# Moving the adjacency transposes, the attention matmuls and the first scoring steps earlier in the group pipeline of `phase_aggregate`

A Trainium2 kernel in raw Bass, reviewed for correctness before it was run.

## The reference

~~~python
import numpy as np
import jax
import jax.numpy as jnp
def _softmax(x, axis=-1):
    return jax.nn.softmax(x, axis=axis)
def _gelu(x):
    return jax.nn.gelu(x, approximate=True)
def _silu(x):
    return jax.nn.silu(x)
def _sigmoid(x):
    return jax.nn.sigmoid(x)
def _layernorm(x, axis=-1, eps=1e-05):
    m = jnp.mean(x, axis=axis, keepdims=True)
    v = jnp.var(x, axis=axis, keepdims=True)
    return (x - m) / jnp.sqrt(v + eps)
def _scatter_add(tgt, idx, src, axis=0):
    return tgt.at[idx].add(src)
def _segment_sum(src, seg, n):
    return jax.ops.segment_sum(src, seg, n)
kernel_name = 'mk_gnn_ffn_d1_gnn_r64_79c2c3'
def setup_inputs(seed: int=0):
    np.random.seed(seed)
    _w = jnp.asarray
    def _rec_inputs():
        import jax
        import jax.numpy as jnp
        _gk = jax.random.key(seed)
        x = -8.776e-05 + 1 * jax.random.normal(jax.random.fold_in(_gk, 1), (20000, 256), jnp.float32)
        src = jax.random.randint(jax.random.fold_in(_gk, 2), (10000,), 0, 20000, jnp.int32)
        dst = jax.random.randint(jax.random.fold_in(_gk, 3), (10000,), 0, 20000, jnp.int32)
        _o = jnp.argsort(dst, stable=True)
        src = src[_o]
        dst = dst[_o]
        return (x, src, dst)
    x, src, dst = _rec_inputs()
    def _L0_gnn_setup():
        import jax, jax.numpy as jnp
        import numpy as np
        N = 20000
        E = 5000
        IN = 256
        HID = 512
        OUT = 256
        H = 4
        C1 = HID // 2 // H
        NEG_SLOPE = 0.2
        def gat_conv(x, src, dst, W, a_s, a_d, b, heads, ch):
            h = (x @ W).reshape(-1, heads, ch)
            al_s = jnp.einsum('nhc,hc->nh', h, a_s)
            al_d = jnp.einsum('nhc,hc->nh', h, a_d)
            e = jax.nn.leaky_relu(al_s[src] + al_d[dst], NEG_SLOPE)
            m = jax.ops.segment_max(e, dst, num_segments=N)
            ex = jnp.exp(e - m[dst])
            denom = jax.ops.segment_sum(ex, dst, num_segments=N)
            alpha = ex / denom[dst]
            out = jax.ops.segment_sum(alpha[:, :, None] * h[src], dst, num_segments=N)
            return out.reshape(-1, heads * ch) + b
        key = jax.random.key(seed)
        ks = jax.random.split(key, 10)
        s = 0.1
        return {'x': jax.random.normal(ks[0], (N, IN), jnp.float32), 'edge_index': jax.random.randint(ks[1], (2, E), 0, N, dtype=jnp.int64), 'W1': jax.random.normal(ks[2], (IN, H * C1), jnp.float32) * s, 'att_src1': jax.random.normal(ks[3], (H, C1), jnp.float32) * s, 'att_dst1': jax.random.normal(ks[4], (H, C1), jnp.float32) * s, 'b1': jax.random.normal(ks[5], (H * C1,), jnp.float32) * s, 'W2': jax.random.normal(ks[6], (H * C1, OUT), jnp.float32) * s, 'att_src2': jax.random.normal(ks[7], (1, OUT), jnp.float32) * s, 'att_dst2': jax.random.normal(ks[8], (1, OUT), jnp.float32) * s, 'b2': jax.random.normal(ks[9], (OUT,), jnp.float32) * s}
    _L0_gnn_all = _L0_gnn_setup()
    _L0_gnn_in = {k: v for k, v in _L0_gnn_all.items() if k in ('W1', 'att_src1', 'att_dst1', 'b1', 'W2', 'att_src2', 'att_dst2', 'b2')}
    del _L0_gnn_all
    def _L0_ffn_setup():
        import jax, jax.numpy as jnp
        import numpy as np
        BN_EPS = 0.001
        def _bn(h, g, b, m, v):
            return g * (h - m) * jax.lax.rsqrt(v + BN_EPS) + b
        key = jax.random.key(seed)
        ks = jax.random.split(key, 8)
        B, F, Df = (256, 64, 256)
        E, H, D = (8, 256, 256)
        s1 = 1.0 / np.sqrt(Df)
        s2 = 1.0 / np.sqrt(H)
        return {'x': jax.random.normal(ks[0], (B, F, Df), jnp.float32), 'Wr': jax.random.normal(ks[1], (Df, E), jnp.float32) * s1, 'br': jnp.zeros((E,), jnp.float32), 'W1': jax.random.normal(ks[2], (E, Df, H), jnp.float32) * s1, 'b1': jnp.zeros((E, H), jnp.float32), 'g1': jnp.ones((E, H), jnp.float32), 'be1': jnp.zeros((E, H), jnp.float32), 'm1': jnp.zeros((E, H), jnp.float32), 'v1': jnp.ones((E, H), jnp.float32), 'W2': jax.random.normal(ks[3], (E, H, H), jnp.float32) * s2, 'b2': jnp.zeros((E, H), jnp.float32), 'g2': jnp.ones((E, H), jnp.float32), 'be2': jnp.zeros((E, H), jnp.float32), 'm2': jnp.zeros((E, H), jnp.float32), 'v2': jnp.ones((E, H), jnp.float32), 'Wo': jax.random.normal(ks[4], (E, H, D), jnp.float32) * s2, 'bo': jnp.zeros((E, D), jnp.float32)}
    _L0_ffn_all = _L0_ffn_setup()
    _L0_ffn_in = {k: v for k, v in _L0_ffn_all.items() if k in ('Wr', 'br', 'W1', 'b1', 'g1', 'be1', 'm1', 'v1', 'W2', 'b2', 'g2', 'be2', 'm2', 'v2', 'Wo', 'bo')}
    del _L0_ffn_all
    return {'x': x, 'src': src, 'dst': dst, 'L0_gnn_W1': _L0_gnn_in['W1'], 'L0_gnn_att_src1': _L0_gnn_in['att_src1'], 'L0_gnn_att_dst1': _L0_gnn_in['att_dst1'], 'L0_gnn_b1': _L0_gnn_in['b1'], 'L0_gnn_W2': _L0_gnn_in['W2'], 'L0_gnn_att_src2': _L0_gnn_in['att_src2'], 'L0_gnn_att_dst2': _L0_gnn_in['att_dst2'], 'L0_gnn_b2': _L0_gnn_in['b2'], 'L0_ffn_Wr': _L0_ffn_in['Wr'], 'L0_ffn_br': _L0_ffn_in['br'], 'L0_ffn_W1': _L0_ffn_in['W1'], 'L0_ffn_b1': _L0_ffn_in['b1'], 'L0_ffn_g1': _L0_ffn_in['g1'], 'L0_ffn_be1': _L0_ffn_in['be1'], 'L0_ffn_m1': _L0_ffn_in['m1'], 'L0_ffn_v1': _L0_ffn_in['v1'], 'L0_ffn_W2': _L0_ffn_in['W2'], 'L0_ffn_b2': _L0_ffn_in['b2'], 'L0_ffn_g2': _L0_ffn_in['g2'], 'L0_ffn_be2': _L0_ffn_in['be2'], 'L0_ffn_m2': _L0_ffn_in['m2'], 'L0_ffn_v2': _L0_ffn_in['v2'], 'L0_ffn_Wo': _L0_ffn_in['Wo'], 'L0_ffn_bo': _L0_ffn_in['bo']}
def reference(x, src, dst, L0_gnn_W1, L0_gnn_att_src1, L0_gnn_att_dst1, L0_gnn_b1, L0_gnn_W2, L0_gnn_att_src2, L0_gnn_att_dst2, L0_gnn_b2, L0_ffn_Wr, L0_ffn_br, L0_ffn_W1, L0_ffn_b1, L0_ffn_g1, L0_ffn_be1, L0_ffn_m1, L0_ffn_v1, L0_ffn_W2, L0_ffn_b2, L0_ffn_g2, L0_ffn_be2, L0_ffn_m2, L0_ffn_v2, L0_ffn_Wo, L0_ffn_bo):
    import jax
    import jax.numpy as jnp
    def _L0_gnn_ref(x, edge_index, W1, att_src1, att_dst1, b1, W2, att_src2, att_dst2, b2):
        import jax, jax.numpy as jnp
        import numpy as np
        N = 20000
        E = 5000
        IN = 256
        HID = 512
        OUT = 256
        H = 4
        C1 = HID // 2 // H
        NEG_SLOPE = 0.2
        def gat_conv(x, src, dst, W, a_s, a_d, b, heads, ch):
            h = (x @ W).reshape(-1, heads, ch)
            al_s = jnp.einsum('nhc,hc->nh', h, a_s)
            al_d = jnp.einsum('nhc,hc->nh', h, a_d)
            e = jax.nn.leaky_relu(al_s[src] + al_d[dst], NEG_SLOPE)
            m = jax.ops.segment_max(e, dst, num_segments=N)
            ex = jnp.exp(e - m[dst])
            denom = jax.ops.segment_sum(ex, dst, num_segments=N)
            alpha = ex / denom[dst]
            out = jax.ops.segment_sum(alpha[:, :, None] * h[src], dst, num_segments=N)
            return out.reshape(-1, heads * ch) + b
        loop = jnp.arange(N, dtype=edge_index.dtype)
        src = jnp.concatenate([edge_index[0], loop])
        dst = jnp.concatenate([edge_index[1], loop])
        h1 = jax.nn.relu(gat_conv(x, src, dst, W1, att_src1, att_dst1, b1, H, C1))
        return gat_conv(h1, src, dst, W2, att_src2, att_dst2, b2, 1, OUT)
    def _L0_ffn_ref(x, Wr, br, W1, b1, g1, be1, m1, v1, W2, b2, g2, be2, m2, v2, Wo, bo):
        import jax, jax.numpy as jnp
        import numpy as np
        BN_EPS = 0.001
        def _bn(h, g, b, m, v):
            return g * (h - m) * jax.lax.rsqrt(v + BN_EPS) + b
        feat = jnp.mean(x, axis=0)
        w = jax.nn.softmax(feat @ Wr + br, axis=-1)
        h = jnp.einsum('bfd,edh->bfeh', x, W1) + b1
        h = jax.nn.relu(_bn(h, g1, be1, m1, v1))
        h = jnp.einsum('bfeh,ehk->bfek', h, W2) + b2
        h = jax.nn.relu(_bn(h, g2, be2, m2, v2))
        y = jnp.einsum('bfeh,ehd->bfed', h, Wo) + bo
        return jnp.einsum('bfed,fe->bfd', y, w)
    edge_index = jnp.stack([src, dst])
    x = x + _L0_gnn_ref(_layernorm(x, axis=-1), edge_index, L0_gnn_W1, L0_gnn_att_src1, L0_gnn_att_dst1, L0_gnn_b1, L0_gnn_W2, L0_gnn_att_src2, L0_gnn_att_dst2, L0_gnn_b2)
    x = x + _L0_ffn_ref(_layernorm(x, axis=-1)[None], L0_ffn_Wr, L0_ffn_br, L0_ffn_W1, L0_ffn_b1, L0_ffn_g1, L0_ffn_be1, L0_ffn_m1, L0_ffn_v1, L0_ffn_W2, L0_ffn_b2, L0_ffn_g2, L0_ffn_be2, L0_ffn_m2, L0_ffn_v2, L0_ffn_Wo, L0_ffn_bo)[0]
    return x
_drawn_inputs = setup_inputs
def setup_inputs(seed=0):
    import zlib
    import numpy as np
    out = dict(_drawn_inputs(seed))
    spreads = {'L0_ffn_br': (0.0, 0.497),
     'L0_ffn_b1': (0.0, 0.63),
     'L0_ffn_g1': (1.0, 0.6),
     'L0_ffn_be1': (0.0, 0.648),
     'L0_ffn_m1': (0.0, 0.644),
     'L0_ffn_v1': (1.0, 0.6),
     'L0_ffn_b2': (0.0, 0.446),
     'L0_ffn_g2': (1.0, 0.589),
     'L0_ffn_be2': (0.0, 0.471),
     'L0_ffn_m2': (0.0, 0.454),
     'L0_ffn_v2': (1.0, 0.6),
     'L0_ffn_bo': (0.0, 0.328)}
    factors = {}
    for name, (base, spread) in spreads.items():
        noise = np.random.default_rng([zlib.crc32(name.encode()), seed]).standard_normal(out[name].shape)
        drawn = base * np.exp(spread * noise) if base else spread * noise
        out[name] = jnp.asarray(drawn.astype(out[name].dtype))
    for name, factor in factors.items():
        out[name] = (out[name] * factor).astype(out[name].dtype)
    return out
~~~

## The kernel before

This version passed the check below.

Parts that the change does not touch are left out, as marked.

~~~python
import numpy as np
import concourse.bass as bass
from concourse import mybir
from contextlib import ExitStack
F32 = mybir.dt.float32
F32R = mybir.dt.float32r
BF16 = mybir.dt.bfloat16
I32 = mybir.dt.int32
ALU = mybir.AluOpType
ACT = mybir.ActivationFunctionType
AX = mybir.AxisListType
P = 128
LN_EPS = 1e-5
BN_EPS = 1e-3
SLOPE = 0.2
BIG = 3e38
NOWHERE = 1 << 20
TILE = 128
GROUP = 8
SUPER = 4
def ring(eng, count, front, back, slots=2):
    front(0, 0, 0)
# ... lines 23 to 61 left out
def gnn_ffn(nc, x, src, dst, W1, as1, ad1, b1, W2, as2, ad2, b2, Wr, br,
            fW1, fb1, g1, be1, m1, v1, fW2, fb2, g2, be2, m2, v2, Wo, bo, out):
    N, D = x.shape
    E = src.shape[0]
    HEADS, CH = as1.shape
    HID = HEADS * CH
    NE, _, FH = fW1.shape
    KD = D // P
    KH = FH // P
    SROWS = P * SUPER
    NSUPER = -(-N // SROWS)
    TAIL = N - (NSUPER - 1) * SROWS
    NT = NSUPER * SROWS // TILE
    NG = NT // GROUP
    NPAD = NT * TILE
    EROWS = 125
    ECOLS = E // EROWS
# ... lines 79 to 82 left out
    def dram(name, shape, dt=F32):
        return nc.dram_tensor(name, shape, dt, kind="Internal").ap()
# ... lines 85 to 90 left out
    def sem(name, ctx=top):
        return ctx.enter_context(nc.semaphore(name))
    def sb(ctx, name, shape, dt=F32):
        return ctx.enter_context(nc.sbuf_tensor(name, shape, dt))
    def ps(ctx, name, shape, dt=F32):
        return ctx.enter_context(nc.psum_tensor(name, shape, dt))
# ... lines 97 to 127 left out
def phase_edges_and_layer1(v):
    nc, sem, sb, ps = v["nc"], v["sem"], v["sb"], v["ps"]
    N, D, E, HEADS, CH, HID, NE, FH = (v[n] for n in ("N", "D", "E", "HEADS", "CH", "HID", "NE", "FH"))
    KD, KH, NSUPER, TAIL, NT, EROWS, ECOLS, NPAD = (v[n] for n in ("KD", "KH", "NSUPER", "TAIL", "NT", "EROWS", "ECOLS", "NPAD"))
# ... lines 132 to 137 left out
    HCOLS = W1COLS
    with ExitStack() as ctx:
        S = lambda name: sem("a_" + name, ctx)
# ... lines 141 to 159 left out
        KHID = HID // P
# ... lines 161 to 403 left out
def phase_edge_by_edge(v, layer):
    nc, sem, sb = v["nc"], v["sem"], v["sb"]
    E, NT = v["E"], v["NT"]
    H = v["HEADS"] if layer == 1 else 1
    F = v["HID"] if layer == 1 else v["D"]
    COLS = v["W1COLS"] if layer == 1 else v["W2COLS"]
    C = F // H
# ... lines 411 to 413 left out
    with ExitStack() as ctx:
        S = lambda name: sem(f"s{layer}_" + name, ctx)
        T = lambda name, shape, dt=F32: sb(ctx, f"s{layer}_" + name, shape, dt)
# ... lines 417 to 446 left out
                with sp.Fori(0, E) as e:
                    s = sp.value_load(edges[0:1, bass.ds(e, 1), 0], min_val=0, max_val=v["N"] - 1)
                    d = sp.value_load(edges[0:1, bass.ds(e, 1), 1], min_val=0, max_val=v["N"] - 1)
                    sp.dma_start(src_row[:], saved[bass.ds(s, 1), 0:COLS]).then_inc(rows_loaded, 16)
                    sp.dma_start(row[:], table[bass.ds(d, 1), :]).then_inc(rows_loaded, 16)
                    sp.dma_start(st[:], state[bass.ds(d, 1), 0:2 * H].rearrange("p (s h) -> p s h", s=2)).then_inc(rows_loaded, 16)
                    sp.wait_ge(row_ready, e + 1)
                    sp.dma_start(table[bass.ds(d, 1), :], row[:]).then_inc(rows_stored, 16)
                    sp.dma_start(state[bass.ds(d, 1), 0:2 * H].rearrange("p (s h) -> p s h", s=2), st[:]).then_inc(rows_stored, 16)
                    sp.wait_ge(rows_stored, 32 * e + 32)
                    sp.sem_inc(passed, 1)
        @block.scalar
        def _(act):
            with act.If(act.value_load(bad_i[0:1, 0:1], min_val=0, max_val=1) > 0):
                with act.Fori(0, E) as e:
                    act.wait_ge(df_ready, e + 1)
                    nc.scalar.activation(ex[:], df[:], ACT.Exp).then_inc(ex_ready, 1)
        @block.vector
        def _(dve):
            with dve.If(dve.value_load(bad_i[0:1, 0:1], min_val=0, max_val=1) > 0):
                init = Chain(dve, dve_chain, 1)
                with dve.Fori(0, NT) as t:
                    init.round(t)
                    dve.wait_ge(parts_loaded, 16 * t + 16)
                    init.link(nc.vector.tensor_tensor(first[:, 0], parts[:, 0], parts[:, 1], ALU.add))
                    nc.vector.scalar_tensor_tensor(out=first[:, 0], in0=first[:, 0], scalar=SLOPE, in1=first[:, 0],
                                                   op0=ALU.mult, op1=ALU.max)
                    nc.vector.memset(first[:, 1], 1.0).then_inc(first_ready, 1)
                chain = Chain(dve, dve_edge, 9)
                with dve.Fori(0, E) as e:
                    chain.round(e)
                    heads = lambda t: t[:, 0:F].rearrange("p (h c) -> p h c", h=H)
                    wide = lambda t: t.unsqueeze(2).broadcast_to([1, H, C])
                    dve.wait_ge(rows_loaded, 48 * e + 48)
                    chain.link(nc.vector.tensor_tensor(score[:], src_row[:, F:F + H], row[:, F + H:F + 2 * H], ALU.add))
                    chain.link(nc.vector.scalar_tensor_tensor(out=score[:], in0=score[:], scalar=SLOPE, in1=score[:],
                                                              op0=ALU.mult, op1=ALU.max))
                    chain.link(nc.vector.tensor_tensor(top[:], st[:, 0], score[:], ALU.max))
                    nc.vector.tensor_tensor(df[:, 0], st[:, 0], top[:], ALU.subtract)
                    nc.vector.tensor_tensor(df[:, 1], score[:], top[:], ALU.subtract).then_inc(df_ready, 1)
                    dve.wait_ge(ex_ready, e + 1)
                    chain.link(nc.vector.tensor_tensor(w[:, 0], st[:, 1], ex[:, 0], ALU.mult))
                    chain.link(nc.vector.tensor_tensor(st[:, 1], w[:, 0], ex[:, 1], ALU.add))
                    chain.link(nc.vector.tensor_scalar(st[:, 0], top[:], 1.0, None, ALU.mult))
                    chain.link(nc.vector.reciprocal(inv[:], st[:, 1]))
                    nc.vector.tensor_tensor(w[:, 0], w[:, 0], inv[:], ALU.mult)
                    chain.link(nc.vector.tensor_tensor(w[:, 1], ex[:, 1], inv[:], ALU.mult))
                    nc.vector.tensor_tensor(heads(add), heads(src_row), wide(w[:, 1]), ALU.mult)
                    chain.link(nc.vector.tensor_tensor(heads(row), heads(row), wide(w[:, 0]), ALU.mult))
                    nc.vector.tensor_tensor(row[:, 0:F], row[:, 0:F], add[:], ALU.add).then_inc(row_ready, 1)
                    chain.close()
def phase_aggregate(v, layer):
    nc, sem, sb, ps = v["nc"], v["sem"], v["sb"], v["ps"]
    N, D, NG = (v[n] for n in ("N", "D", "NG"))
    H = v["HEADS"] if layer == 1 else 1
    F = v["HID"] if layer == 1 else D
    COLS = v["W1COLS"] if layer == 1 else v["W2COLS"]
    C = F // H
    table = v["h1_table"] if layer == 1 else v["h2_table"]
    ident, iota_row, windows, place = v["ident"], v["iota_row"], v["windows"], v["place"]
    KF = F // P
    R = GROUP * H
    ROWS = GROUP * TILE
    SLOTS = 3
    OC = v["W2COLS"] if layer == 1 else D
    AD, ROW, MAX, NEW, SUM = 0, 2 * R, 2 * R + 2 * P, 3 * R + 2 * P, 4 * R + 2 * P
    assert SUM + 2 * R <= 512
    with ExitStack() as ctx:
        S = lambda name: sem(f"g{layer}_" + name, ctx)
        T = lambda name, shape, dt=F32: sb(ctx, f"g{layer}_" + name, shape, dt)
        sources = [T(f"sources{b}", [P, GROUP], I32) for b in range(SLOTS)]
        gat = [T(f"gat{b}", [P, GROUP, COLS]) for b in range(SLOTS)]
        own = [T(f"own{b}", [P, GROUP, COLS]) for b in range(SLOTS)]
        sel = [T(f"sel{b}", [P, GROUP, TILE]) for b in range(SLOTS)]
        selT = T("selT", [P, GROUP, P])
        ad = T("ad", [P, GROUP, 2, H])
        sc = T("sc", [P, 2, GROUP, H])
        rep = T("rep", [P, GROUP, H])
        rows_t = T("rows_t", [R, 2, P])
        news = T("news", [R, P + 1])
        pen = T("pen", [R, P + 1])
        run = T("run", [R, P])
        back_t = T("back_t", [R, P])
        mx = T("mx", [P, GROUP, H])
        df = T("df", [P, 2, GROUP, H])
        ex = [T(f"ex{b}", [P, GROUP, 2, H]) for b in range(SLOTS)]
        w = [T(f"w{b}", [P, 2, GROUP, H]) for b in range(SLOTS)]
        res = [T(f"res{b}", [P, GROUP, OC]) for b in range(SLOTS)]
        bad_far = T("bad_far", [P, 1])
        if layer == 2:
            part = [T(f"part{q}", [P, F]) for q in range(2)]
        else:
            agg = [T(f"agg{q}", [P, F]) for q in range(2)]
            aggT = [T(f"aggT{q}", [P, KF, P]) for q in range(2)]
        selp = ps(ctx, f"g{layer}_selp", [P, GROUP, P])
        small = ps(ctx, f"g{layer}_small", [P, 512])
        SUMS = 2 if layer == 1 else GROUP
        if layer == 1:
            sump = [ps(ctx, f"g1_sump{q}", [P, 512]) for q in range(SUMS)]
            aggp = [ps(ctx, f"g1_aggp{q}", [P, 512]) for q in range(2)]
            outp = ps(ctx, "g1_outp", [P, 512])
            sum_of = lambda u: sump[u % SUMS][:, 0:F]
        else:
            sump = ps(ctx, "g2_sump", [P, SUMS, F])
            sum_of = lambda u: sump[:, u, :]
        gathered = [S(f"gathered{b}") for b in range(SLOTS)]
        own_loaded = [S(f"own_loaded{b}") for b in range(SLOTS)]
        res_stored = [S(f"res_stored{b}") for b in range(SLOTS)]
        place_ready, sel_ready, selp_ready, selT_ready, ad_ready = (
            S(n) for n in ("place_ready", "sel_ready", "selp_ready", "selT_ready", "ad_ready"))
        sc_ready, rows_ready, runs_ready, max_ready, df_ready, exp_ready, msg_ready = (
            S(n) for n in ("sc_ready", "rows_ready", "runs_ready", "max_ready", "df_ready", "exp_ready", "msg_ready"))
        wsum_ready, w_ready = S("wsum_ready"), S("w_ready")
        sums_ready, agg_ready, dve_chain, tile_chain = (S(n) for n in ("sums_ready", "agg_ready", "dve_chain", "tile_chain"))
        if layer == 1:
            aggp_ready, aggT_ready, outp_ready, out_taken = (S(n) for n in ("aggp_ready", "aggT_ready", "outp_ready", "out_taken"))
        else:
            xb_ready = S("xb_ready")
        pool_chain, bad_ready = S("pool_chain"), S("bad_ready")
        block = ctx.enter_context(nc.Block())
        def tile_rows(table, g, rows=ROWS):
            return table[bass.ds(g * ROWS, rows), :].rearrange("(j p) d -> p j d", p=P)
        def groups(eng, select, weigh, tile, after=0):
            def body(g, b, k):
                for u in range(GROUP + after):
                    tile(g, b, k, u)
                    if u < GROUP and not (isinstance(g, int) and g + 1 >= NG):
                        weigh(g + 1, (b + 1) % SLOTS, k + (b + 1) // SLOTS, u)
                    if u < GROUP and not (isinstance(g, int) and g + 2 >= NG):
                        select(g + 2, (b + 2) % SLOTS, u)
            for u in range(GROUP):
                select(0, 0, u)
            for u in range(GROUP):
                weigh(0, 0, 0, u)
                select(1, 1, u)
            turns = (NG - 2) // SLOTS
            for g in range(SLOTS):
                body(g, g, 0)
            if turns > 1:
                with eng.Fori(1, turns) as k:
                    for b in range(SLOTS):
                        body(SLOTS * k + b, b, k)
            for g in range(SLOTS * turns, NG):
                body(g, g % SLOTS, g // SLOTS)
        @block.sync
        def _(sp):
            def load(g, b, k):
                wait_count(sp, agg_ready, (g - 2) * GROUP)
                sp.dma_start(own[b][:], tile_rows(table, g)).then_inc(own_loaded[b], 16)
                if layer == 2:
                    if not (isinstance(g, int) and g < SLOTS):
                        sp.wait_ge(res_stored[b], 16 * k)
                    if isinstance(g, int) and g == NG - 1:
                        full = (N - g * ROWS) // P
                        rest = N - g * ROWS - full * P
                        sp.dma_start(res[b][:, 0:full], tile_rows(v["x"], g, full * P)).then_inc(own_loaded[b], 16)
                        sp.dma_start(res[b][0:rest, full], v["x"][N - rest:N, :]).then_inc(own_loaded[b], 16)
                    else:
                        sp.dma_start(res[b][:], tile_rows(v["x"], g)).then_inc(own_loaded[b], 16)
            def store(g, b, k):
                if layer == 1:
                    sp.wait_ge(out_taken, (g + 1) * GROUP)
                    sp.dma_start(tile_rows(v["h2_table"], g), res[b][:]).then_inc(res_stored[b], 16)
                else:
                    sp.wait_ge(agg_ready, (g + 1) * GROUP)
                    sp.dma_start(tile_rows(v["x2_table"], g), res[b][:]).then_inc(res_stored[b], 16)
            ring(sp, NG, load, stores_later(store, NG, SLOTS), SLOTS)
            for b in range(SLOTS):
                sp.wait_ge(res_stored[b], 16 * ((NG - b + SLOTS - 1) // SLOTS))
        own_dmas = 1 if layer == 1 else 2
        def own_count(g, k):
            more = 1 if layer == 2 and isinstance(g, int) and g == NG - 1 else 0
            return 16 * own_dmas * k + 16 * (own_dmas + more)
        @block.gpsimd
        def _(pool):
            nc.gpsimd.memset(news[:], 1.0).then_inc(place_ready, 1)
            def gather(g, b, k):
                wait_count(pool, sums_ready, (g - 2) * GROUP)
                nc.gpsimd.tensor_copy(sources[b][:], windows[:, bass.ds(g * GROUP, GROUP), 0]).then_inc(pool_chain, 1)
                hold(pool, pool_chain, g + 1, v["waits_passed"])
                for j in range(GROUP):
                    pool.indirect_dma_start(gat[b][:, j, :], None, table,
                                            bass.IndirectOffsetOnAxis(ap=sources[b][:, j:j + 1], axis=0)).then_inc(gathered[b], 16)
            def residual(g, b, k):
                if layer == 2:
                    pool.wait_ge(own_loaded[b], own_count(g, k))
                    nc.gpsimd.tensor_tensor(res[b][:], res[b][:], v["b2_row"][:].unsqueeze(1).broadcast_to([P, GROUP, D]),
                                            ALU.add).then_inc(xb_ready, 1)
            ring(pool, NG, gather, residual, SLOTS)
        @block.scalar
        def _(act):
            def select(g, b, u):
                if u == 7:
                    act.wait_ge(selp_ready, g + 1)
                    wait_count(act, ad_ready, g)
                    for q in range(2):
                        ins = nc.scalar.activation(selT[:, q * 4:q * 4 + 4, :], selp[:, q * 4:q * 4 + 4, :], ACT.Copy)
                    ins.then_inc(selT_ready, 1)
            def weigh(g, b, k, u):
                if u == 3:
                    act.wait_ge(df_ready, g + 1)
                    nc.scalar.activation(ex[b][:].rearrange("p j s h -> p s j h"), df[:], ACT.Exp).then_inc(exp_ready, 1)
            def tile(g, b, k, u):
                if layer == 2:
                    return
                n = g * GROUP + u
                if 1 <= u <= GROUP:
                    act.wait_ge(aggp_ready, n)
                    for c in range(KF):
                        ins = nc.scalar.activation(aggT[(u - 1) % 2][:, c, :], aggp[(u - 1) % 2][:, c * P:(c + 1) * P], ACT.Relu,
                                                   bias=v["b1_col"][:, c:c + 1])
                    ins.then_inc(aggT_ready, 1)
                if u >= 2:
                    act.wait_ge(outp_ready, n - 1)
                    if u == 2 and not (isinstance(g, int) and g < SLOTS):
                        act.wait_ge(res_stored[b], 16 * k)
                    nc.scalar.activation(res[b][:, u - 2, :], outp[:, 0:OC], ACT.Copy).then_inc(out_taken, 1)
            groups(act, select, weigh, tile, 2)
        @block.vector
        def _(dve):
            nc.vector.tensor_scalar(bad_far[:], v["bad"][:], float(NOWHERE), None, ALU.mult).then_inc(bad_ready, 1)
            dve.wait_ge(bad_ready, 1)
            nc.vector.scalar_tensor_tensor(out=place[:], in0=windows[:, :, 1], scalar=bad_far[:, 0:1], in1=v["tile_base"][:],
                                           op0=ALU.add, op1=ALU.subtract).then_inc(place_ready, 1)
            dve.wait_ge(place_ready, 2)
            chain = Chain(dve, dve_chain, 10)
            chain_t = Chain(dve, tile_chain, 2 if layer == 1 else 1)
            heads = lambda t: t.rearrange("p (h c) -> p h c", h=H)
            def select(g, b, u):
                if u == 6:
                    wait_count(dve, sums_ready, (g - 2) * GROUP)
                    for j in range(GROUP):
                        ins = nc.vector.tensor_scalar(sel[b][:, j, :], iota_row[:], place[:, bass.ds(g * GROUP + j, 1)], None,
                                                      ALU.is_equal)
                    ins.then_inc(sel_ready, 1)
            def weigh(g, b, k, u):
                if u == 1:
                    chain.round(g)
                    dve.wait_ge(ad_ready, g + 1)
                    chain.link(nc.vector.tensor_copy(ad[:], small[:, AD:AD + 2 * R].rearrange("p (j s h) -> p j s h", j=GROUP, s=2)))
                    nc.vector.tensor_scalar(rep[:], place[:, bass.ds(g * GROUP, GROUP)].unsqueeze(2).broadcast_to([P, GROUP, H]),
                                            1.0, None, ALU.mult)
                    dve.wait_ge(gathered[b], 16 * GROUP * k + 16 * GROUP)
                    nc.vector.tensor_tensor(sc[:, 0], gat[b][:, :, F:F + H], ad[:, :, 1, :], ALU.add)
                    chain.link(nc.vector.tensor_tensor(sc[:, 1], ad[:, :, 0, :], ad[:, :, 1, :], ALU.add))
                    nc.vector.scalar_tensor_tensor(out=sc[:], in0=sc[:], scalar=SLOPE, in1=sc[:], op0=ALU.mult,
                                                   op1=ALU.max).then_inc(sc_ready, 1)
                if u == 2:
                    dve.wait_ge(rows_ready, g + 1)
                    chain.link(nc.vector.tensor_copy(rows_t[:], small[0:R, ROW:ROW + 2 * P].rearrange("r (s e) -> r s e", s=2)))
                    chain.link(nc.vector.tensor_tensor(news[:, 1:P], rows_t[:, 1, 1:P], rows_t[:, 1, 0:P - 1], ALU.not_equal))
                    chain.link(nc.vector.tensor_scalar(pen[:], news[:, 0:P + 1], -BIG, None, ALU.mult))
                    chain.link(nc.vector.tensor_tensor_scan(run[:], pen[:, 0:P], rows_t[:, 0, :], -BIG, ALU.add, ALU.max))
                    nc.vector.tensor_tensor_scan(back_t[:, ::-1], pen[:, 1:P + 1][:, ::-1], run[:, ::-1], -BIG, ALU.add,
                                                 ALU.max).then_inc(runs_ready, 1)
                if u == 3:
                    dve.wait_ge(max_ready, g + 1)
                    chain.link(nc.vector.tensor_tensor(mx[:], small[:, MAX:MAX + R].rearrange("p (j h) -> p j h", j=GROUP), sc[:, 1], ALU.max))
                    chain.link(nc.vector.tensor_tensor(df[:], sc[:], mx[:].unsqueeze(1).broadcast_to([P, 2, GROUP, H]), ALU.subtract))
                    nc.vector.tensor_scalar(df[:], df[:], 0.0, None, ALU.min).then_inc(df_ready, 1)
                if u == 4:
                    dve.wait_ge(exp_ready, g + 1)
                    nc.vector.scalar_tensor_tensor(
                        out=ex[b][:, :, 1, :], in0=ex[b][:, :, 1, :], scalar=-1.0,
                        in1=small[:, NEW:NEW + R].rearrange("p (j h) -> p j h", j=GROUP), op0=ALU.add, op1=ALU.mult)
                    nc.vector.tensor_tensor(
                        gat[b][:, :, 0:F].rearrange("p j (h c) -> p j h c", h=H), gat[b][:, :, 0:F].rearrange("p j (h c) -> p j h c", h=H),
                        ex[b][:, :, 0, :].unsqueeze(3).broadcast_to([P, GROUP, H, C]), ALU.mult).then_inc(msg_ready, 1)
                if u == 6:
                    sums = small[:, SUM:SUM + 2 * R].rearrange("p (j s h) -> p s j h", j=GROUP, s=2)
                    dve.wait_ge(wsum_ready, g + 1)
                    chain.link(nc.vector.tensor_scalar(w[b][:, 0], sums[:, 1], 1.0, None, ALU.add))
                    chain.link(nc.vector.tensor_tensor(w[b][:, 1], w[b][:, 0], sums[:, 0], ALU.add))
                    nc.vector.reciprocal(w[b][:, 1], w[b][:, 1]).then_inc(w_ready, 1)
                    chain.close()
            def tile(g, b, k, u):
                chain_t.round(g * GROUP + u)
                mine, q = own[b][:, u, 0:F], u % 2
                if u == 0:
                    dve.wait_ge(w_ready, g + 1)
                    if layer == 2:
                        dve.wait_ge(xb_ready, g + 1)
                if layer == 1:
                    wait_count(dve, aggp_ready, g * GROUP + u - 1)
                    chain_t.link(nc.vector.tensor_tensor(heads(agg[q][:]), heads(mine),
                                                         w[b][:, 0, u, :].unsqueeze(2).broadcast_to([P, H, C]), ALU.mult))
                dve.wait_ge(sums_ready, g * GROUP + (u if layer == 1 else u | 1) + 1)
                if layer == 1:
                    chain_t.link(nc.vector.tensor_tensor(agg[q][:], sum_of(u), agg[q][:], ALU.add))
                    nc.vector.tensor_tensor(heads(agg[q][:]), heads(agg[q][:]), w[b][:, 1, u, :].unsqueeze(2).broadcast_to([P, H, C]),
                                            ALU.mult).then_inc(agg_ready, 1)
                else:
                    chain_t.link(nc.vector.scalar_tensor_tensor(out=part[q][:], in0=mine, scalar=w[b][:, 0, u, 0:1],
                                                                in1=sum_of(u), op0=ALU.mult, op1=ALU.add))
                    nc.vector.scalar_tensor_tensor(out=res[b][:, u, :], in0=part[q][:], scalar=w[b][:, 1, u, 0:1],
                                                   in1=res[b][:, u, :], op0=ALU.mult, op1=ALU.add).then_inc(agg_ready, 1)
                chain_t.close()
            groups(dve, select, weigh, tile)
        @block.tensor
        def _(pe):
            def select(g, b, u):
                if u == 7:
                    pe.wait_ge(sel_ready, g + 1)
                    wait_count(pe, selT_ready, g)
                    for j in range(GROUP):
                        ins = nc.tensor.transpose(selp[:, j, :], sel[b][:, j, :], ident[:])
                    ins.then_inc(selp_ready, 1)
            def weigh(g, b, k, u):
                if u == 0:
                    pe.wait_ge(selT_ready, g + 1)
                    pe.wait_ge(own_loaded[b], own_count(g, k))
                    wait_count(pe, w_ready, g)
                    for j in range(GROUP):
                        ins = nc.tensor.matmul(small[:, AD + j * 2 * H:AD + (j + 1) * 2 * H], selT[:, j, :], own[b][:, j, F:F + 2 * H],
                                               start=True, stop=True)
                    ins.then_inc(ad_ready, 1)
                if u == 2:
                    pe.wait_ge(sc_ready, g + 1)
                    nc.tensor.transpose(small[0:R, ROW:ROW + P], sc[:, 0].rearrange("p j h -> p (j h)"), ident[:])
                    nc.tensor.transpose(small[0:R, ROW + P:ROW + 2 * P], rep[:].rearrange("p j h -> p (j h)"), ident[:]).then_inc(rows_ready, 1)
                if u == 3:
                    hold(pe, runs_ready, g + 1, v["waits_passed"])
                    nc.tensor.transpose(small[:, MAX:MAX + R], back_t[:], ident[0:R, 0:R])
                    nc.tensor.transpose(small[:, NEW:NEW + R], news[:, 0:P], ident[0:R, 0:R]).then_inc(max_ready, 1)
                if u == 5:
                    pe.wait_ge(msg_ready, g + 1)
                    for j in range(GROUP):
                        ins = nc.tensor.matmul(small[:, SUM + j * 2 * H:SUM + (j + 1) * 2 * H], sel[b][:, j, :],
                                               ex[b][:, j].rearrange("p s h -> p (s h)"), start=True, stop=True)
                    ins.then_inc(wsum_ready, 1)
            def tile(g, b, k, u):
                n = g * GROUP + u
                for t in ((u,) if layer == 1 else range(GROUP) if u == 0 else ()):
                    if t < GROUP:
                        wait_count(pe, agg_ready, g * GROUP + t - 1 if layer == 1 else (g - 1) * GROUP + (t | 1) + 1)
                        nc.tensor.matmul(sum_of(t), sel[b][:, t, :], gat[b][:, t, 0:F], start=True, stop=True).then_inc(sums_ready, 1)
                if layer == 2:
                    return
                if 1 <= u <= GROUP:
                    q = (u - 1) % 2
                    pe.wait_ge(agg_ready, n)
                    wait_count(pe, aggT_ready, n - 2)
                    for c in range(KF):
                        ins = nc.tensor.transpose(aggp[q][:, c * P:(c + 1) * P], agg[q][:, c * P:(c + 1) * P], ident[:])
                    ins.then_inc(aggp_ready, 1)
                if u >= 2:
                    q = u % 2
                    pe.wait_ge(aggT_ready, n - 1)
                    wait_count(pe, out_taken, n - 2)
                    for c in range(KF):
                        ins = nc.tensor.matmul(outp[:, 0:OC], aggT[q][:, c, :], v["W2x"][:, c, :],
                                               start=(c == 0), stop=(c == KF - 1))
                    ins.then_inc(outp_ready, 1)
            groups(pe, select, weigh, tile, 0 if layer == 2 else 2)
def phase_experts(v):
    nc, sem, sb, ps = v["nc"], v["sem"], v["sb"], v["ps"]
    D, NE, FH, KD, KH, NSUPER, TAIL = (v[n] for n in ("D", "NE", "FH", "KD", "KH", "NSUPER", "TAIL"))
    ident, wh, wl, scale, shift = v["ident"], v["wh"], v["wl"], v["scale"], v["shift"]
    last = NSUPER - 1
    with ExitStack() as ctx:
        S = lambda name: sem("e_" + name, ctx)
        T = lambda name, shape, dt=F32: sb(ctx, "e_" + name, shape, dt)
        xin = [T(f"xin{b}", [P, SUPER, D]) for b in range(2)]
        z = T("z", [P, SUPER, D])
        z_hi = [T(f"z_hi{b}", [P, KD, SUPER * P], F32R) for b in range(2)]
        z_lo = [T(f"z_lo{b}", [P, KD, SUPER * P], F32R) for b in range(2)]
        stats = T("stats", [P, SUPER, 6])
        mv = T("mv", [P, SUPER, 2])
        vare = T("vare", [P, SUPER])
        rstd = T("rstd", [P, SUPER])
        logit = T("logit", [P, SUPER, NE])
        top1 = T("top1", [P, SUPER])
        tot = T("tot", [P, SUPER])
        share = [T(f"share{b}", [P, SUPER, NE]) for b in range(2)]
        shareT = T("shareT", [NE, SUPER * P])
        acc = [T(f"acc{b}", [P, SUPER, D]) for b in range(2)]
        h = [T(f"h{l}", [P, KH, SUPER * P]) for l in (1, 2)]
        h_hi = [T(f"h{l}_hi", [P, KH, SUPER * P], F32R) for l in (1, 2)]
        h_lo = [T(f"h{l}_lo", [P, KH, SUPER * P], F32R) for l in (1, 2)]
        up = [ps(ctx, f"e_u{l}", [P, KH, 512]) for l in (1, 2)]
        yp = ps(ctx, "e_y", [P, SUPER, D])
        misc = ps(ctx, "e_misc", [P, 2, 512])
        x_loaded = [S(f"x_loaded{b}") for b in range(2)]
        out_stored = [S(f"out_stored{b}") for b in range(2)]
        (var_ready, rstd_ready, z_ready, zT_ready, z_hi_ready, z_lo_ready, logit_ready, exp_in, exp_ready, share_ready,
         shareT_p, shareT_ready, bias_ready, acc_ready, dve_chain) = (
            S(n) for n in ("var_ready", "rstd_ready", "z_ready", "zT_ready", "z_hi_ready", "z_lo_ready", "logit_ready", "exp_in",
                           "exp_ready", "share_ready", "shareT_p", "shareT_ready", "bias_ready", "acc_ready", "dve_chain"))
        u_ready = [S(f"u{l}_ready") for l in (1, 2)]
        hi_ready = [S(f"h{l}_hi_ready") for l in (1, 2)]
        lo_ready = [S(f"h{l}_lo_ready") for l in (1, 2)]
        y_ready, y_taken, tot_ready = S("y_ready"), S("y_taken"), S("tot_ready")
        width = lambda i: 1 if isinstance(i, int) and i == last else SUPER
        HALVES = 2
        halves = lambda i: 1 if isinstance(i, int) and i == last else HALVES
        def half_count(i, e, q):
            if isinstance(i, int) and i == last:
                return last * NE * HALVES + e + 1
            return (i * NE + e) * HALVES + q + 1
        def experts(eng, ahead, step):
            def body(i, b, k):
                for e in range(NE):
                    step(i, b, k, e)
                    if not (isinstance(i, int) and i == last):
                        ahead(i + 1, 1 - b, k + b, e)
            for e in range(NE):
                ahead(0, 0, 0, e)
            step(0, 0, 0, -1)
            body(0, 0, 0)
            body(1, 1, 0)
            turns = (NSUPER - 1) // 2
            with eng.Fori(1, turns) as k:
                body(2 * k, 0, k)
                body(2 * k + 1, 1, k)
            for i in range(2 * turns, NSUPER):
                body(i, i % 2, i // 2)
        block = ctx.enter_context(nc.Block())
        @block.sync
        def _(sp):
            def load(i, b, k):
                wait_count(sp, acc_ready, i - 1)
                if isinstance(i, int) and i == last:
                    sp.dma_start(xin[b][:, 0:1, :], row_view(v["x2_table"], i, P, 1)).then_inc(x_loaded[b], 16)
                else:
                    sp.dma_start(xin[b][:], row_view(v["x2_table"], i)).then_inc(x_loaded[b], 16)
            def store(i, b, k):
                sp.wait_ge(y_taken, half_count(i, NE - 1, halves(i) - 1))
                if isinstance(i, int) and i == last:
                    sp.dma_start(row_view(v["out"], i, TAIL, 1), acc[b][0:TAIL, 0:1, :]).then_inc(out_stored[b], 16)
                else:
                    sp.dma_start(row_view(v["out"], i), acc[b][:]).then_inc(out_stored[b], 16)
            ring(sp, NSUPER, load, stores_later(store, NSUPER))
            for b in range(2):
                sp.wait_ge(out_stored[b], 16 * (NSUPER // 2))
        @block.gpsimd
        def _(pool):
            def power(i, b, k):
                pool.wait_ge(var_ready, i + 1)
                nc.gpsimd.tensor_tensor(rstd[:], vare[:], v["eps_half"][:, 0:SUPER], ALU.pow).then_inc(rstd_ready, 1)
            ring(pool, NSUPER, power, lambda i, b, k: None)
        @block.scalar
        def _(act):
            def ahead(i, b, k, n):
                w = width(i) * P
                if n == 3:
                    act.wait_ge(zT_ready, i + 1)
                    for c in range(KD):
                        ins = nc.scalar.activation(z_hi[b][:, c, 0:w], misc[:, c, 0:w], ACT.Copy)
                    ins.then_inc(z_hi_ready, 1)
                if n == 5:
# ... lines 897 to 1056 left out
_INS = ["x", "src", "dst", "L0_gnn_W1", "L0_gnn_att_src1", "L0_gnn_att_dst1", "L0_gnn_b1", "L0_gnn_W2", "L0_gnn_att_src2",
# ... lines 1058 to 1060 left out
def kernel(**inputs):
# ... lines 1062 to 1067 left out
    for name in _INS:
        a = _np.ascontiguousarray(inputs[name])
        arrays[f"in_{name}"] = a
        args.append(nc.dram_tensor(f"in_{name}", a.shape, _mybir.dt.from_np(a.dtype), kind="ExternalInput").ap())
    shape = inputs["x"].shape
    args.append(nc.dram_tensor("out_0", shape, _mybir.dt.float32, kind="ExternalOutput").ap())
# ... lines 1074 to 1077 left out
~~~

## The change

The change shortens the dependency chain at the head of each group in the aggregation phase. The selection mask, its transposes and its PSUM evacuation each move up one step. The matmuls that spread the destination attention terms move from `weigh` into the last step of `select`, one body earlier. With `ad_ready` already raised, VectorE can start scoring at step 0, and the row and max transposes on TensorE follow one step sooner. `select` now receives the slot's turn `k`, so that it can wait for the group's own rows.

~~~diff
--- before.py
+++ after.py
@@ -572,14 +572,14 @@
                     tile(g, b, k, u)
                     if u < GROUP and not (isinstance(g, int) and g + 1 >= NG):
                         weigh(g + 1, (b + 1) % SLOTS, k + (b + 1) // SLOTS, u)
                     if u < GROUP and not (isinstance(g, int) and g + 2 >= NG):
-                        select(g + 2, (b + 2) % SLOTS, u)
+                        select(g + 2, (b + 2) % SLOTS, k + (b + 2) // SLOTS, u)
             for u in range(GROUP):
-                select(0, 0, u)
+                select(0, 0, 0, u)
             for u in range(GROUP):
                 weigh(0, 0, 0, u)
-                select(1, 1, u)
+                select(1, 1, 0, u)
             turns = (NG - 2) // SLOTS
             for g in range(SLOTS):
                 body(g, g, 0)
             if turns > 1:
@@ -634,10 +634,10 @@
                                             ALU.add).then_inc(xb_ready, 1)
             ring(pool, NG, gather, residual, SLOTS)
         @block.scalar
         def _(act):
-            def select(g, b, u):
-                if u == 7:
+            def select(g, b, k, u):
+                if u == 6:
                     act.wait_ge(selp_ready, g + 1)
                     wait_count(act, ad_ready, g)
                     for q in range(2):
                         ins = nc.scalar.activation(selT[:, q * 4:q * 4 + 4, :], selp[:, q * 4:q * 4 + 4, :], ACT.Copy)
@@ -671,17 +671,17 @@
             dve.wait_ge(place_ready, 2)
             chain = Chain(dve, dve_chain, 10)
             chain_t = Chain(dve, tile_chain, 2 if layer == 1 else 1)
             heads = lambda t: t.rearrange("p (h c) -> p h c", h=H)
-            def select(g, b, u):
-                if u == 6:
+            def select(g, b, k, u):
+                if u == 5:
                     wait_count(dve, sums_ready, (g - 2) * GROUP)
                     for j in range(GROUP):
                         ins = nc.vector.tensor_scalar(sel[b][:, j, :], iota_row[:], place[:, bass.ds(g * GROUP + j, 1)], None,
                                                       ALU.is_equal)
                     ins.then_inc(sel_ready, 1)
             def weigh(g, b, k, u):
-                if u == 1:
+                if u == 0:
                     chain.round(g)
                     dve.wait_ge(ad_ready, g + 1)
                     chain.link(nc.vector.tensor_copy(ad[:], small[:, AD:AD + 2 * R].rearrange("p (j s h) -> p j s h", j=GROUP, s=2)))
                     nc.vector.tensor_scalar(rep[:], place[:, bass.ds(g * GROUP, GROUP)].unsqueeze(2).broadcast_to([P, GROUP, H]),
@@ -743,29 +743,29 @@
                 chain_t.close()
             groups(dve, select, weigh, tile)
         @block.tensor
         def _(pe):
-            def select(g, b, u):
-                if u == 7:
+            def select(g, b, k, u):
+                if u == 6:
                     pe.wait_ge(sel_ready, g + 1)
                     wait_count(pe, selT_ready, g)
                     for j in range(GROUP):
                         ins = nc.tensor.transpose(selp[:, j, :], sel[b][:, j, :], ident[:])
                     ins.then_inc(selp_ready, 1)
-            def weigh(g, b, k, u):
-                if u == 0:
+                if u == 7:
                     pe.wait_ge(selT_ready, g + 1)
                     pe.wait_ge(own_loaded[b], own_count(g, k))
                     wait_count(pe, w_ready, g)
                     for j in range(GROUP):
                         ins = nc.tensor.matmul(small[:, AD + j * 2 * H:AD + (j + 1) * 2 * H], selT[:, j, :], own[b][:, j, F:F + 2 * H],
                                                start=True, stop=True)
                     ins.then_inc(ad_ready, 1)
-                if u == 2:
+            def weigh(g, b, k, u):
+                if u == 1:
                     pe.wait_ge(sc_ready, g + 1)
                     nc.tensor.transpose(small[0:R, ROW:ROW + P], sc[:, 0].rearrange("p j h -> p (j h)"), ident[:])
                     nc.tensor.transpose(small[0:R, ROW + P:ROW + 2 * P], rep[:].rearrange("p j h -> p (j h)"), ident[:]).then_inc(rows_ready, 1)
-                if u == 3:
+                if u == 2:
                     hold(pe, runs_ready, g + 1, v["waits_passed"])
                     nc.tensor.transpose(small[:, MAX:MAX + R], back_t[:], ident[0:R, 0:R])
                     nc.tensor.transpose(small[:, NEW:NEW + R], news[:, 0:P], ident[0:R, 0:R]).then_inc(max_ready, 1)
                 if u == 5:
~~~

## The check

The check is the build for the chip, then a run in the instruction-level simulator with its race detector on. The run must end, and the outputs must be finite and agree with the reference within bounds. The ways it can end:

A. it passes
B. a data race: two accesses to the same memory (SBUF, PSUM or DRAM) that nothing orders, a PSUM bank conflict among them
C. a semaphore race: a wait that different increments can meet, or an increment or clear that is not ordered with a wait and can change what the wait sees
D. deadlock or hang: instructions wait on each other for ever, whether the build finds the cycle, the simulator stops, or the run times out
E. NaN or inf turns up in an output or on the way
F. wrong values: finite, but they differ from the reference by more than the check allows
G. a read of memory that was never written or still holds another tile's data, or an access out of bounds
H. the build refuses the kernel: no space, an operand or instruction that the hardware rules do not allow, or a check of the builder such as low-precision accumulation
I. the chip stops the program with an error

## The review, before the run

Sizes: N = 20000, so NSUPER = 40, NT = 160 and NG = 20. With SLOTS = 3, `turns` = 18 // 3 = 6. Bodies 0 to 2 are Python ints, the `Fori` covers groups 3 to 17, and bodies 18 and 19 are ints again.

**Order across engines, body g, layer 1.**
- VectorE step 0 needs `ad_ready` ≥ g+2. TensorE raises it in body g-1, step 7.
- TensorE step 1 needs `sc_ready` from VectorE step 0. TensorE step 2 needs `runs_ready` from VectorE step 2, whose own waits (`rows_ready`, `aggp_ready`, `sums_ready`) are met by TensorE work issued earlier.
- TensorE step 6 needs `sel_ready` from VectorE step 5.
- TensorE step 7 needs `selT_ready` from ScalarE step 6 and `w_ready` from VectorE step 6.
- No cycle found. The prologue closes the same way: the AD matmuls of group 1 wait for `w_ready` ≥ 1, which `weigh(0, 0, 0, 6)` raises.

**PSUM `small`, one bank.** The moved AD matmuls of group g+2 wait for `w_ready` ≥ g+2, which follows VectorE's last read of the bank for group g+1. VectorE's next read waits for `ad_ready`, and the row transposes wait for `sc_ready`. TensorE and VectorE still alternate, so no bank conflict. Each matmul is a single start/stop, so the clearing of written-bits does no harm.

**`selp`, `selT`, `sel`.** `selp` is rewritten after `selT_ready` ≥ g+2, and `selT` after `ad_ready` ≥ g+2. `sel[b]` is rewritten after `sums_ready` ≥ g*8, the end of group g-1 in that slot. Safe.

**`own[b]` reuse.** `load(g+2)` waits for `agg_ready` ≥ g*8, so group g-1 has finished with the slot. TensorE needs that load at body g, step 7. If `stores_later` delays by one group, the store ahead of it is group g-1's and cannot block. That helper is not shown, which leaves a small deadlock risk.

**Chain.** `chain.round(g)` moves with the first step. There are still ten links per round.

**Turn index.** `k + (b + 2) // SLOTS` is right: bodies 0, 1, 2 give group 2 turn 0, and groups 3 and 4 turn 1.

**`own_loaded` counts: the place that deserves the least trust.** In layer 2 a normal load makes two increments of 16 on `own_loaded[b]`. The last group makes three: `own`, the full tiles of `res` (544 rows give 4), and the remaining 32 rows. `own_count` adds the third only under `isinstance(g, int) and g == NG - 1`.

Before the change, TensorE made this wait in `weigh(19)`, called from body 18, where the group is an int. Now it is made in `select(19)`, called from body 17. That is the `Fori` at k = 5, b = 2, where `g + 2` is a loop expression, so `more` is 0.

Slot 1 has by then received groups 1, 4, 7, 10, 13 and 16, which is 6 × 32 = 192. TensorE waits for 32 × 6 + 32 = 224, while the complete load reaches 240. Any two of the three DMAs bring the count to 224, including the two `res` pieces without `own`.

The matmul that follows reads `own[b][:, j, F:F + 2 * H]`. All three DMAs are issued from `nc.sync`. The Trainium skill's "DMA: Bandwidth & Descriptors" page says a shared queue does not order completions, and that DMAs sharing a semaphore can fill each other's counts. No other TensorE wait covers this load.

Layer 1 has one DMA per load, so its counts are exact. GpSimd's `residual` wait is unchanged. A simulator run may well land `own` first and give right values, but the race detector should object to a wait that different increments can satisfy. It could also be reported as a data race on `own[1]`.

**Numerics, shapes, dtypes.** The operands are unchanged; only their place in the schedule moves.

Chances: A 7%, B 14%, C 70%, D 4%, E 1%, F 1%, G 2%, H 1%, I 0%.

Forecast: C.

## The result

The version failed with a semaphore race.

~~~text
SemaphoreRace: PE (I-7817) waits for semaphore $201 g2_own_loaded1 >= 224, which can be met by SP (I-6131) (incremented it to 208), SP (I-6133) (incremented it to 224) and also by SP (I-6133) (incremented it to 224), SP (I-6134) (incremented it to 240): on hardware the wait may pass after either.
~~~

## The repair

A later version passed the same check. Against the failing version:

~~~diff
--- before.py
+++ after.py
@@ -573,19 +573,19 @@
                     if u < GROUP and not (isinstance(g, int) and g + 1 >= NG):
                         weigh(g + 1, (b + 1) % SLOTS, k + (b + 1) // SLOTS, u)
                     if u < GROUP and not (isinstance(g, int) and g + 2 >= NG):
                         select(g + 2, (b + 2) % SLOTS, k + (b + 2) // SLOTS, u)
             for u in range(GROUP):
                 select(0, 0, 0, u)
             for u in range(GROUP):
                 weigh(0, 0, 0, u)
                 select(1, 1, 0, u)
-            turns = (NG - 2) // SLOTS
+            turns = (NG - 3) // SLOTS
             for g in range(SLOTS):
                 body(g, g, 0)
             if turns > 1:
                 with eng.Fori(1, turns) as k:
                     for b in range(SLOTS):
                         body(SLOTS * k + b, b, k)
             for g in range(SLOTS * turns, NG):
                 body(g, g % SLOTS, g // SLOTS)
         @block.sync
~~~

## Why

The fault comes from two facts that stopped agreeing. `own_count` tells the last group apart only when its number is a Python int: `more = 1 if layer == 2 and isinstance(g, int) and g == NG - 1 else 0`. The change moved TensorE's `pe.wait_ge(own_loaded[b], own_count(g, k))` from `weigh`, which looks one group ahead, into `select`, which looks two ahead. `groups` kept `turns = (NG - 2) // SLOTS`.

With NG = 20 and SLOTS = 3, `turns` is 6. The `Fori` runs k from 1 to 5 and covers groups 3 to 17. Its last body is group 17, at k = 5 and b = 2. There `select(g + 2, (b + 2) % SLOTS, k + (b + 2) // SLOTS, u)` is the call for group 19, slot 1, turn 6. The group is a loop expression at that point, so `more` is 0. In layer 2 `own_dmas` is 2, so the wait is 16·2·6 + 16·2 = 224. This is the wait in the message.

On the load side, slot 1 has taken groups 1, 4, 7, 10, 13 and 16. Each made two increments of 16, 192 in all. The load of group 19 makes three: `own`, `res[b][:, 0:full]` and `res[b][0:rest, full]`. In code order they bring the count to 208, 224 and 240, the values the tool gives for I-6131, I-6133 and I-6134. In whole increments of 16, reaching 224 takes two of the three. The tool lists the first with the second, and the second with the third. In the second pairing the `own` load need not have landed, yet the matmuls behind the wait read `own[b][:, j, F:F + 2 * H]`.

Before the change the same wait was in `weigh`. The last loop body, 17, made it for group 18, an ordinary group. Group 19 was reached from the unrolled body 18, where the int test worked and the wait was 240. So the old bound `(NG - 2) // SLOTS` was exactly right for a one-ahead wait.

The repair is one line: `turns = (NG - 3) // SLOTS`. It gives 17 // 3 = 5, so the loop covers groups 3 to 14 and groups 15 to 19 are unrolled. Body 17 is now unrolled with g = 17, b = 2, k = 5, and calls `select(19, 1, 6, u)` with an int. `own_count` then returns 192 + 48 = 240, the full total, which no proper subset of the three increments can reach. The general condition is that the last loop body's two-ahead group, SLOTS·turns + 1, is at most NG − 2. The new bound states just that.

This cures the fault and does more than quiet the check: TensorE now waits until every DMA of that load has completed. The repair applies to TensorE, VectorE and ScalarE in both layers, since they share `groups`; the load and gather queues run through `ring` and are unchanged. Layer 1 did not need it, because `own_dmas` is 1 and its last load is a single DMA.

The shifted step numbers, the new `k` argument and the prologue calls are untouched by the repair, and the turn arithmetic in them is right. They needed no correction.

A separate semaphore per slot for the `own` DMA would also remove the ambiguity (not run). The evidence does not settle whether the failing version would have given right values, since the tool reports a race and not a comparison.

## On a chip

It could do harm on a chip: the Trainium skill's "DMA: Bandwidth & Descriptors" page says that DMAs on one queue are not ordered in completion and that DMAs in flight on one semaphore can fill each other's counts. The layer-2 attention matmuls of group 19 could then read rows of `own[1]` left from group 16 and give finite wrong values for that group. How often the timing would allow it is not shown; no chip run appears above.

## The review in hindsight

The forecast was right, and the cause was named with numbers that the tool message bears out: a wait of 224, a full total of 240, slot 1. The review's 192 before the load fits the tool's first count of 208. The deciding step was to ask from which body the moved wait is now made for the last group: "That is the `Fori` at k = 5, b = 2, where `g + 2` is a loop expression, so `more` is 0." Working out `turns` first made this visible, and setting it beside the old call from body 18 showed why the earlier version had passed.

The review also rightly cleared layer 1 by its one DMA per load; the message names only the `g2` semaphore. It allowed for a data race on `own[1]` as another way of reporting the same fault, but ranked it lower. The review has no real flaw. It stopped short of noting that `turns = (NG - 2) // SLOTS` is the bound that had to move with the lookahead, which would have named the repair.

## What to carry to other kernels

When a wait moves to an earlier stage of a software pipeline, recompute which loop body now makes it for the last trip, and whether any special case tested with `isinstance(g, int)` can still hold there. The number of peeled trips must exceed the longest lookahead that carries such a special case. When several DMAs of one load share a semaphore, a wait below the full total can be met by a subset that leaves out the needed one, because the queue does not order their completions.
